# A change to a kernel

A Trainium2 kernel in raw Bass. Each change is traced through the code before it is run; then its result is given, and at the end why.

## The inputs

From the reference program:

~~~python
kernel_name = 'mk_cond_resid_d2_seqx_r2_5c0246'
~~~

The reference program's inputs, by name, type and shape:

~~~text
x: float32 [64, 128, 512]
cond_1024: float32 [64, 512]
L0_cond_W_f: float32 [512, 512]
L0_cond_b_f: float32 [512]
L0_cond_W_i: float32 [512, 512]
L0_cond_b_i: float32 [512]
L0_cond_W_h: float32 [512, 512]
L0_cond_b_h: float32 [512]
L1_cond_W_z: float32 [512, 512]
L1_cond_U_z: float32 [512, 512]
L1_cond_C_z: float32 [512, 512]
L1_cond_b_z: float32 [512]
L1_cond_W_r: float32 [512, 512]
L1_cond_U_r: float32 [512, 512]
L1_cond_C_r: float32 [512, 512]
L1_cond_b_r: float32 [512]
L1_cond_W: float32 [512, 512]
L1_cond_U: float32 [512, 512]
L1_cond_C: float32 [512, 512]
L1_cond_b: float32 [512]
~~~

## The kernel

This version passes the check below. Parts that the changes do not touch are left out, as marked.

~~~python
from contextlib import ExitStack
import concourse.bass as bass
from concourse import mybir
# ... lines 4 to 9 stand in the diff
AX = mybir.AxisListType
P = 128
KT = 4
B = 64
T = 128
NCH = 16
BC = B // NCH
TC = T // NCH
# ... lines 18 to 23 stand in the diff
JOINT = T - 2 * TC
LAST = (3, 6, 7)
PRODUCTS = ((0, 0), (1, 0), (0, 1))
def build(nc, x, cond, w1, b1, w2, u2, c2, b2, out):
    ctx = ExitStack()
    with ctx:
        def sb(name, n, dt=F32):
# ... lines 31 to 61 stand in the diff
        hn, Hst = two_each[0:2], two_each[2:4]
        xbuf = [raw01[:, 2048:4096], ST[:, 0:2048], raw01[:, 0:2048]]
        HL, RL = (sb(n, 2 * KT * B, F16)[:, :].rearrange("p (e s b) -> p e s b", e=KT, s=2) for n in ("HL", "RL"))
        hhi, hlo, rhi, rlo = HL[:, :, 0], HL[:, :, 1], RL[:, :, 0], RL[:, :, 1]
# ... lines 66 to 73 stand in the diff
            return d_x[c % 3], 16 * (c // 3 + (c % 3 > 0))
        def by_k(a):
            return a.rearrange("p (k n) -> p k n", k=KT)
# ... lines 77 to 92 stand in the diff
        s_ones, s_mask, s_lzero = sem("ones"), sem("mask"), sem("lzero")
# ... lines 94 to 111 stand in the diff
        s_rh, s_pr, s_zh, s_pz, s_ch, s_pc = (sem(n) for n in ("r_high", "prer_", "z_high", "prez_", "c_high", "preh_"))
        s_r, s_rhi, s_rf, s_rlo = (sem(n) for n in ("r", "rhi", "rf_", "rlo"))
        s_zc, s_z, s_zch, s_hh, s_t1 = (sem(n) for n in ("zc_", "z", "zch", "hh", "t1_"))
        s_hhi, s_H, s_hlo, s_hn, s_y = (sem(n) for n in ("hhi", "H", "hlo", "hn_", "y"))
        def pair_order(q):
            if q == 0:
                return ((0, 0), (0, 1), (1, 0), (1, 1), (2, 0), (2, 1))
# ... lines 119 to 128 stand in the diff
        def emptied(i):
# ... lines 130 to 135 stand in the diff
                e.wait_ge(*emptied(place[group] - 8))
        def slot(n):
            return slice((n % 2) * 512, (n % 2 + 1) * 512)
        def segments(n):
# ... lines 140 to 170 stand in the diff
        @block.sync
        def _(sp):
            def load_w1(i):
                g, half = W1_ORDER[i]
                sp.dma_start(half256(stage_k(g), half), half256(by_k(staged[g]), half)).then_inc(d_w1[i], 16)
            def load_stage(n):
                sp.dma_start(stage_at(n), staged[n]).then_inc(d_stage[n], 16)
            load_w1(0)
            for i, k in enumerate((0, 2)):
                sp.dma_start(xbuf[0][:, k * 512:(k + 2) * 512], x[0][:, k * 512:(k + 2) * 512]).then_inc(d_x0[i], 16)
            load_w1(1)
            sp.dma_start(B1, b1).then_inc(d_b1, 16)
            for i in range(2, 6):
                load_w1(i)
            sp.dma_start(CT, cond).then_inc(d_cond, 16)
# ... lines 186 to 194 stand in the diff
                    if c + 2 < NCH:
                        sp.wait_ge(s_px, 2 * c)
                        sp.dma_start(xbuf[(c + 2) % 3], x[c + 2]).then_inc(d_x[(c + 2) % 3], 16)
# ... lines 198 to 231 stand in the diff
                    sp.wait_ge(s_y, TC * (j + 1))
                    sp.dma_start(out[j], raw[j % 4]).then_inc(d_out[j % 4], 16)
                    if j + 4 < NCH:
                        sp.wait_ge(d_out[j % 4], 16 * (j // 4 + 1))
                        load_x1(j + 4)
                else:
                    for i, tt in enumerate(LAST):
                        a = LAST[i - 1] + 1 if i else 0
                        sp.wait_ge(s_y, TC * j + tt + 1)
                        sp.dma_start(out[j].rearrange("p (t n) -> p t n", t=TC)[:, a:tt + 1],
                                     YL[:, a:tt + 1].rearrange("p t e b -> p t (e b)")).then_inc(d_last[tt], 16)
            for j in range(NCH - 5, NCH - 1):
                sp.wait_ge(d_out[j % 4], 16 * (j // 4 + 1))
            for tt in LAST:
                sp.wait_ge(d_last[tt], 16)
        @block.scalar
        def _(act):
# ... lines 249 to 255 stand in the diff
                act.activation(XS[:, 0, 0, k:k + 2], by_k(xbuf[0])[:, k:k + 2], ACT.Copy).then_inc(s_x0hi, 1)
            for i in range(1, 6):
                w1_hi(i)
            def x_hi(c):
                act.wait_ge(*x_landed(c))
# ... lines 261 to 275 stand in the diff
                    e = n % KT
                    if n == 0:
                        act.wait_ge(d_b1, 16)
                    act.wait_ge(s_mm[0], n + 1)
# ... lines 280 to 315 left out
            for q in range(NQ):
# ... lines 317 to 324 left out
                if q < NQ - 1:
# ... lines 326 to 353 stand in the diff
                    act.wait_ge(s_pr, 2 * t + h + 1)
                    act.activation(two(rg, h), two(rg, h), ACT.Sigmoid).then_inc(s_r, 1)
                act.wait_ge(s_pz, t + 1)
                act.activation(zc, zg, ACT.Sigmoid, scale=-1.0).then_inc(s_zc, 1)
# ... lines 358 to 362 left out
                if t >= 2:
# ... lines 364 to 375 stand in the diff
            dve.memset(Hst[1], 0.0).then_inc(s_Hzero, 1)
# ... lines 377 to 383 stand in the diff
                dve.wait_ge(s_x0hi, i + 1)
                dve.tensor_tensor(XS[:, 0, 1, k:k + 2], by_k(xbuf[0])[:, k:k + 2], XF[:, 0, 0, k:k + 2],
                                  ALU.subtract).then_inc(s_x0lo, 1)
# ... lines 387 to 426 left out
            def finish(q):
# ... lines 428 to 435 left out
                if h == 0 and c >= 2:
                    dve.wait_ge(d_x1d[c % 2], 16 * (c // 2))
                dve.wait_ge(s_scanh, 2 * q + 2)
                dve.wait_ge(s_px, q + 1)
                o = x1c[c % 2].rearrange("p (j r t) -> p r j t", j=NCH, t=TC)[:, h * 8:(h + 1) * 8]
                g, v = (w.rearrange("p (r j t) -> p r j t", r=8, j=NCH) for w in (Gb[q % 2], Eb))
                dve.tensor_tensor(o, g, v, ALU.add).then_inc(s_x1, 1)
# ... lines 443 to 481 stand in the diff
                dve.wait_ge(s_cmm, C_ORDER.index(g) + 1)
                for e in range(KT):
# ... lines 484 to 544 stand in the diff
                w = 2 * B if joint else B
# ... lines 546 to 558 stand in the diff
                j, tt = divmod(t, TC)
# ... lines 560 to 598 left out
                dve.tensor_tensor(Hn, t1, zc, ALU.add).then_inc(s_H, 1)
                if t < T - 1:
                    dve.wait_ge(s_hhi, 2 * t + 2)
                    dve.wait_ge(s_H, t + 1)
                    dve.tensor_tensor(hlo, Hn, hhi, ALU.subtract).then_inc(s_hlo, 1)
# ... lines 604 to 609 stand in the diff
                              raw[(NCH - 1) % 4].rearrange("p (c e b t) -> p t e c b", c=NCH, e=KT, t=TC)[:, TC - 1],
                              hn[(T - 1) % 2].rearrange("p e (c b) -> p e c b", c=NCH), ALU.add).then_inc(s_y, 1)
        @block.tensor
        def _(pe):
# ... lines 614 to 617 left out
            def condition(g):
                b, n = bank("v", g), C_STAGE[g]
                s = stage_k(n)
                pe.wait_ge(d_cond, 16)
                pe.wait_ge(d_stage[n], 16)
                wait_bank(pe, "v", g)
                for e in range(KT):
                    for k in range(KT):
                        op = pe.matmul(ps[b][:, e * B:(e + 1) * B], s[:, k, e * P:(e + 1) * P], CT[:, k, :],
                                       start=k == 0, stop=k == KT - 1)
# ... lines 628 to 635 stand in the diff
                    wait_bank(pe, g, 2 * q + a)
                    for n in range(12):
                        (wp, xp), k = PRODUCTS[n // KT], n % KT
                        if c == 0 and a == 0:
                            if n == 0:
                                pe.wait_ge(s_w1hi, 3 * h + g + 1)
                            if n == KT:
                                pe.wait_ge(s_w1lo, 3 * h + g + 1)
# ... lines 644 to 647 left out
                        if c and h == 0 and i == 0 and n == 0:
# ... lines 649 to 683 stand in the diff
                for kk in (0, 1):
                    if s_hi is not None:
# ... lines 686 to 696 stand in the diff
                per = 2 * B if joint else B
                split = banks[0] != banks[1]
                for e in range(KT):
                    for k in range(KT):
# ... lines 701 to 707 stand in the diff
            for t in range(T):
                fill = fills_of_step(t)
                joint = t < JOINT
                if t == 0:
                    for b in range(5):
                        pe.wait_ge(*emptied(max(m for m in range(len(groups)) if m % 8 == b)))
# ... lines 714 to 735 left out
                for item in fill[LOOK:]:
                    project(*item)
        @block.gpsimd
        def _(pool):
            pool.memset(MK, 1.0).then_inc(s_ones, 1)
# ... lines 741 to 752 stand in the diff
                if t:
                    pool.wait_ge(s_H, t)
                else:
# ... lines 756 to 776 stand in the diff
# ... lines 777 to 779 left out
    tile = lambda w: np.ascontiguousarray(w.reshape(KT, P, 512).transpose(1, 0, 2).reshape(P, KT * 512))
    bias = lambda *b: np.ascontiguousarray(np.stack([v.reshape(KT, P) for v in b]).transpose(2, 0, 1))
# ... lines 782 to 803 left out
~~~

## The check

Each version is built for the chip and then run in the instruction-level simulator with its race detector on. The run must end, and the outputs must be finite and agree with the reference within bounds. A version can fail by a data race, a semaphore race, a deadlock, NaN or inf, wrong values, a read of memory that it has not written, or a refusal by the build. The simulator fills memory that was never written with NaN and refuses most reads of bytes that still belong to an earlier tile.

## Change 1, to the kernel above

~~~diff
--- before.py
+++ after.py
@@ -4,6 +4,7 @@
 F32 = mybir.dt.float32
 F32R = mybir.dt.float32r
 F16 = mybir.dt.float16
+BF16 = mybir.dt.bfloat16
 I32 = mybir.dt.int32
 ALU = mybir.AluOpType
 ACT = mybir.ActivationFunctionType
@@ -18,6 +19,9 @@
 NQ = 2 * NCH
 EPS = 1e-8
 HS = 2.0 ** 14
+EXPONENT = 0x7F800000
+FLOOR = 2.0 ** -90
+EARLY = NCH - 2
 LOOK = 4
 FILL = 18
 WARM = 14
@@ -31,31 +35,40 @@
             return ctx.enter_context(nc.sbuf_tensor(name, [P, n], dt))
         def sem(name):
             return ctx.enter_context(nc.semaphore(name))
+        w2d = nc.dram_tensor("w2_scratch", [3, P, 2 * KT * 512], F16, kind="Internal").ap()
         x1d = nc.dram_tensor("x1_scratch", [NCH, P, NCH, KT * TC * BC], F32, kind="Internal").ap()
-        W = sb("W", 2 * 3 * KT * 512, F32R)[:, :].rearrange("p (h g k n) -> p h g k n", h=2, g=3, k=KT)
+        w_at = -(-nc.sbuf_base // 32) * 32
+        W = sb("W", 3 * 2 * KT * 512, F32R)[:, :].rearrange("p (g h k n) -> p g h k n", g=3, h=2, k=KT)
+        WF = W.bitcast(F32)
+        xs_at = -(-nc.sbuf_base // 32) * 32
         XS = sb("XS", 2 * 2 * KT * 512, F32R)[:, :].rearrange("p (s h k n) -> p s h k n", s=2, h=2, k=KT)
-        XF, WF = XS.bitcast(F32), W.bitcast(F32)
-        U = sb("U", 2 * 3 * KT * 512, F16)[:, :].rearrange("p (h g k n) -> p h g k n", h=2, g=3, k=KT)
+        XF = XS.bitcast(F32)
+        U = sb("U", 3 * 2 * KT * 512, F16)[:, :].rearrange("p (g h k n) -> p g h k n", g=3, h=2, k=KT)
+        def over(name, offset, n, dt=F32):
+            return nc.alloc_sbuf_tensor_at(name, [P, n], dt, offset=offset)[:, :]
         raw01 = sb("raw01", 2 * 2048)
         AR = sb("AR", 16640)
-        raw = [raw01[:, 0:2048], raw01[:, 2048:4096], AR[:, 12288:14336], AR[:, 14336:16384]]
+        stage = [AR[:, 12288:14336], AR[:, 14336:16384]]
+        raw = [stage[0], raw01[:, 0:2048], raw01[:, 2048:4096], over("raw3", xs_at + 8192, 2048)]
         x1c = [AR[:, 0:2048], AR[:, 2048:4096]]
         Fb = [AR[:, 4096:5120], AR[:, 5120:6144]]
         Ib = [AR[:, 6144:7168], AR[:, 7168:8192]]
         Gb = [AR[:, 8192:9216], AR[:, 9216:10240]]
         Eb = AR[:, 10240:11264]
         MK = AR[:, 11264:11776]
-        stage = [AR[:, 12288:14336], AR[:, 14336:16384]]
-        XP = [AR[:, 6144 * i:6144 * (i + 1)].rearrange("p (g e n) -> p g e n", g=3, e=KT) for i in range(2)]
-        YL = AR[:, 0:2048].rearrange("p (t e b) -> p t e b", t=TC, e=KT)
+        W2 = over("W2", w_at, 12288, F16).rearrange("p (i h k n) -> p i h k n", i=3, h=2, k=KT)
+        XB = [a.rearrange("p (h k n) -> p h k n", h=2, k=KT) for a in (stage[1].bitcast(F16), over("XB1", xs_at, 4096, F16))]
+        XP = [a.rearrange("p (g e n) -> p g e n", g=3, e=KT) for a in (over("XP0", w_at + 24576, 6144), AR[:, 0:6144])]
+        YL = AR[:, 6144:8192].rearrange("p (t e b) -> p t e b", t=TC, e=KT)
+        junk = sb("junk", 1024, BF16)[:, :]
         Lb = sb("Lb", 8 * 129)[:, :]
         Ls = Lb.rearrange("p (s t) -> p s t", t=129)
         CT = sb("CT", KT * B)[:, :].rearrange("p (k b) -> p k b", k=KT)
         B1 = sb("B1", 12)[:, :].rearrange("p (g e) -> p g e", g=3)
         B2 = sb("B2", 12)[:, :].rearrange("p (g e) -> p g e", g=3)
         V = sb("V", 12 * B)[:, :].rearrange("p (g e b) -> p g e b", g=3, e=KT)
-        am, mx, ag = sb("am", 6), sb("mx", 4), sb("ag", 4)
-        ee, er, su, du = sb("ee", 4), sb("er", 4), sb("su", 4), sb("du", 4)
+        mx, ag, ee, er, up, dn = (sb(n, 8) for n in ("mx", "ag", "ee", "er", "up", "dn"))
+        xm, dx1 = sb("xm", NQ), sb("dx1", 6)
         ST = sb("ST", 10 * KT * B)
         (rg, zg, hg, rf, zc, t1, *two_each) = [ST[:, i * KT * B:(i + 1) * KT * B].rearrange("p (e b) -> p e b", e=KT)
                                                for i in range(10)]
@@ -66,8 +79,11 @@
         ps = [ctx.enter_context(nc.psum_tensor(f"ps{i}", [P, 512], F32)) for i in range(8)]
         W1F, W1I, W1H, UZ, UR, UH, CR, CZ, WR, WZ, CH, WH = range(12)
         staged = [*w1, *u2, c2[1], c2[0], w2[1], w2[0], c2[2], w2[2]]
+        STAGE = {W1F: 0, W1I: 1, WR: 0, WZ: 1, WH: 0, UZ: 1, UR: 0, UH: 1, CR: 0, CZ: 1, CH: 0}
+        SPLIT = (WR, WZ, WH, UZ, UR, UH)
+        X1A, X1B = 6, 7
         def stage_at(n):
-            return x1c[0] if n in (W1H, CH) else stage[0] if n == WH else stage[n % 2]
+            return x1c[0] if n == W1H else stage[STAGE[n]]
         def stage_k(n):
             return stage_at(n).rearrange("p (k n) -> p k n", k=KT)
         def x_landed(c):
@@ -77,16 +93,23 @@
         def half256(a, half):
             return a[:, :, half * 256:(half + 1) * 256]
         W1_ORDER = [(g, half) for half in range(2) for g in range(3)]
-        C_ORDER = (1, 0, 2)
-        C_STAGE = {1: CR, 0: CZ, 2: CH}
+        C_ORDER = (1, 2, 0)
+        C_STAGE = {1: CR, 2: CH, 0: CZ}
+        C_PAIR = {25: 1, 28: 2, 29: 0}
         W2_ORDER = (1, 0, 2)
-        W2_STAGE = {1: WR, 0: WZ, 2: WH}
+        def split_place(r):
+            return U[:, r] if r < 3 else U[:, SPLIT[r] - UZ]
+        def scale(i):
+            return slice(i, i + 1)
         d_w1 = [sem(f"d_w1_{i}") for i in range(6)]
         d_x0 = [sem("d_x0_0"), sem("d_x0_1")]
         d_x = [sem(f"d_x_{i}") for i in range(3)]
         d_b1, d_cond, d_b2 = sem("d_b1"), sem("d_cond"), sem("d_b2")
         d_stage = {n: sem(f"d_stage_{n}") for n in range(3, 12)}
+        d_w2s = [sem(f"d_w2s_{i}") for i in range(3)]
+        d_w2 = [sem(f"d_w2_{i}") for i in range(3)]
         d_x1d = [sem("d_x1d_0"), sem("d_x1d_1")]
+        d_x1e = sem("d_x1e")
         d_x1r = [sem(f"d_x1r_{i}") for i in range(4)]
         d_out = [sem(f"d_out_{i}") for i in range(4)]
         d_last = {tt: sem(f"d_last_{tt}") for tt in LAST}
@@ -94,18 +117,18 @@
         s_hzero, s_Hzero = sem("hl_zero"), sem("h_zero")
         s_w1hi, s_w1lo, s_x0hi, s_x0lo = sem("w1hi"), sem("w1lo"), sem("x0hi"), sem("x0lo")
         s_xhi, s_xlo = sem("xhi"), sem("xlo")
-        s_umax, s_mx, s_uall, s_uexp, s_ufloor, s_udown, s_urec, s_uup = (sem(n) for n in (
-            "u_max", "u_mx", "u_all", "u_exp", "u_floor", "u_down", "u_rec", "u_up"))
-        s_uhi, s_ulo = sem("uhi"), sem("ulo")
+        s_max, s_all, s_exp, s_inv, s_up, s_dn = (sem(n) for n in ("max", "all", "exp", "inv", "up", "dn"))
+        s_xm, s_dx1 = sem("x1_abs"), sem("dx1")
+        s_shi, s_slo = sem("split_hi"), sem("split_lo")
         s_mm = [sem(f"mm{g}") for g in range(3)]
         s_sig = [sem("sig_f"), sem("sig_i")]
         s_gs, s_fe, s_ni, s_lnf, s_lng = (sem(n) for n in ("gs", "fe", "ni", "ln_f", "ln_g"))
         s_scanl, s_arg, s_expl, s_exps = (sem(n) for n in ("scan_l", "arg", "exp_l", "exp_s"))
         s_s, s_scanh, s_h0, s_px, s_x1 = (sem(n) for n in ("s", "scan_h", "h0", "plus_x", "x1"))
         s_cmm, s_v = sem("c_mm"), sem("v")
-        s_w2hi, s_w2lo = sem("w2hi"), sem("w2lo")
         s_ehi, s_elo = sem("early_hi"), sem("early_lo")
-        s_lasthi, s_lastlo, s_copy = sem("last_hi"), sem("last_lo"), sem("x1copy")
+        s_lasthi, s_lastlo = sem("last_hi"), sem("last_lo")
+        s_pa, s_xpa, s_pb, s_xpb = sem("prj_a"), sem("xp_a"), sem("prj_b"), sem("xp_b")
         s_x1hi, s_x1lo = sem("x1hi"), sem("x1lo")
         s_prj, s_xp = sem("prj"), sem("xp")
         s_R, s_Z, s_C = sem("R"), sem("Z"), sem("C")
@@ -119,10 +142,10 @@
             return ((0, 0), (1, 0), (0, 1), (1, 1), (2, 0), (2, 1))
         groups = []
         for q in range(NQ):
-            if q == NQ - 1:
-                groups.append(("v", 1))
+            if q in C_PAIR:
+                groups.append(("v", C_PAIR[q]))
             groups += [(g, 2 * q + a) for g, a in pair_order(q)]
-        groups += [("v", 0), ("v", 2)]
+        groups += [("a", i) for i in range(12)] + [("b", i) for i in range(3)]
         place = {group: i for i, group in enumerate(groups)}
         def bank(*group):
             return place[group] % 8
@@ -130,6 +153,8 @@
             kind, n = groups[i]
             if kind == "v":
                 return s_v, C_ORDER.index(n) + 1
+            if kind in ("a", "b"):
+                return (s_xpa, n + 1) if kind == "a" else (s_xpb, KT * (n + 1))
             return (s_ni if kind == 2 else s_sig[kind]), n + 1
         def wait_bank(e, *group):
             if place[group] >= 8:
@@ -140,31 +165,30 @@
             return range(4 * (n % 2), 4 * (n % 2) + 4)
         R, C, Z, PB = (0, 1), (2, 3), 4, (5, 6, 7)
         def fills(j, part=None):
-            order = ((0, 0), (0, 1), (1, 0)) if j == 0 else PRODUCTS
-            return [(j, part, g, e, n % KT, *order[n // KT], n) for g in W2_ORDER for e in range(KT) for n in range(3 * KT)]
+            return [(j, part, g, e, n % KT, *PRODUCTS[n // KT], n) for g in W2_ORDER for e in range(KT) for n in range(3 * KT)]
         def fills_of_step(t):
             j, tt = divmod(t, TC)
             todo = fills(NCH - 1, 0) if j == NCH - 2 else fills(NCH - 1, 1) if j == NCH - 1 else fills(j + 1)
             per = 2 * FILL if j == NCH - 1 else FILL
             return todo[per * tt:per * (tt + 1)]
         def number(j, part, g, e):
-            return 12 * (j + (part or 0)) + KT * W2_ORDER.index(g) + e
+            return 12 * (j - 1 + (part or 0)) + KT * W2_ORDER.index(g) + e
         def xp_ready(t, g):
             j, tt = divmod(t, TC)
             return number(j, 2 * tt // TC if j == NCH - 1 else None, g, KT - 1) + 1
-        def columns(part):
-            steps = TC if part is None else TC // 2
-            return slice((part or 0) * steps * B, ((part or 0) + 1) * steps * B)
-        def x1_cols(a, j, e, tag):
-            v = a.rearrange("p (t c b) -> p t c b", t=TC, c=NCH)
-            return v[:, :, 0:NCH - 1] if tag == "early" else v
-        def raw_cols(j, e, tag):
-            v = raw[j % 4].rearrange("p (c e b t) -> p e t c b", c=NCH, e=KT, t=TC)[:, e]
-            return v[:, :, 0:NCH - 1] if tag == "early" else v
-        def last_cols(a):
-            return a.rearrange("p k (t c b) -> p k t c b", t=TC, c=NCH)[:, :, :, NCH - 1]
-        def last_src(j):
-            return x1c[1][:, j * 128:(j + 1) * 128].rearrange("p (e b t) -> p e t b", e=KT, t=TC)
+        def steps_of(part):
+            return slice(0, TC) if part is None else slice(part * TC // 2, (part + 1) * TC // 2)
+        CE = EARLY * BC
+        def by_step(a, n):
+            return a.rearrange("p (n t) -> p t n", n=n)
+        def raw_e(j, e):
+            return raw[j % 4].rearrange("p (c e n) -> p e c n", c=NCH, e=KT)[:, e]
+        def xb_e(j, h, e):
+            return XB[j % 2][:, h, e].rearrange("p (c n) -> p c n", c=NCH)
+        def late_src(c):
+            return x1c[c % 2][:, 0:128].rearrange("p (e n) -> p e n", e=KT)
+        def late_dst(h, c):
+            return XB[0][:, h, :, c * 32:(c + 1) * 32]
         def two(a, h):
             return a[:, 2 * h:2 * h + 2]
         block = ctx.enter_context(nc.Block())
@@ -186,9 +210,10 @@
             sp.dma_start(B2, b2).then_inc(d_b2, 16)
             for c in (1, 2):
                 sp.dma_start(xbuf[c], x[c]).then_inc(d_x[c], 16)
+            sp.wait_ge(s_w1lo, 4)
+            load_stage(SPLIT[0])
             sp.wait_ge(s_w1lo, 5)
-            load_stage(UZ)
-            load_stage(UR)
+            load_stage(SPLIT[1])
             for q in range(NQ):
                 c, h = divmod(q, 2)
                 if h == 0 and c >= 1:
@@ -198,34 +223,42 @@
                     sp.wait_ge(s_x1, 2 * c)
                     sp.dma_start(x1d[:, :, c - 1, :].rearrange("j p n -> p j n"),
                                  x1c[(c - 1) % 2].rearrange("p (j n) -> p j n", j=NCH)).then_inc(d_x1d[(c - 1) % 2], 16)
-                if q in (10, 17, 24):
-                    g = (10, 17, 24).index(q)
-                    sp.wait_ge(s_ulo, KT * (g + 1))
-                    load_stage(UH + g)
-                if q == NQ - 2:
-                    sp.wait_ge(d_x1d[(NCH - 3) % 2], 16 * ((NCH - 3) // 2 + 1))
-                    sp.wait_ge(d_x1d[(NCH - 2) % 2], 16 * ((NCH - 2) // 2 + 1))
-                    sp.wait_ge(s_px, 2 * (NCH - 1))
-                    sp.dma_start(raw[0][:, 0:(NCH - 1) * 128].rearrange("p (c n) -> p c n", n=128),
-                                 x1d[0, :, 0:NCH - 1]).then_inc(d_x1r[0], 16)
+                if q >= 6 and q % 4 == 2 and (q - 6) // 4 < 6:
+                    r = (q - 6) // 4
+                    sp.wait_ge(s_slo, 2 * (r + 1))
+                    if r < 3:
+                        sp.dma_start(w2d[r].rearrange("p (h k n) -> p h k n", h=2, k=KT), U[:, r]).then_inc(d_w2s[r], 16)
+                    load_stage((*SPLIT[2:], CR, CZ)[r])
+                if q == 26:
+                    sp.wait_ge(s_cmm, 1)
                     load_stage(CH)
-                    sp.wait_ge(s_cmm, 1)
-                    load_stage(WR)
-            sp.wait_ge(s_cmm, 2)
-            load_stage(WZ)
+                if q == 2 * EARLY + 1:
+                    sp.wait_ge(s_cmm, 2)
+                    for c in (EARLY - 2, EARLY - 1):
+                        sp.wait_ge(d_x1d[c % 2], 16 * (c // 2 + 1))
+                    sp.dma_start(raw[0][:, 0:EARLY * 128].rearrange("p (c n) -> p c n", n=128),
+                                 x1d[0, :, 0:EARLY]).then_inc(d_x1r[0], 16)
+            def load_w2(i):
+                sp.wait_ge(d_w2s[i], 16)
+                sp.dma_start(W2[:, i], w2d[i].rearrange("p (h k n) -> p h k n", h=2, k=KT)).then_inc(d_w2[i], 16)
+            sp.wait_ge(s_mm[0], 4 * NCH)
+            load_w2(0)
+            load_w2(1)
+            sp.wait_ge(s_mm[1], 4 * NCH)
+            load_w2(2)
             sp.wait_ge(s_x1, NQ)
             sp.dma_start(x1d[:, :, NCH - 1, :].rearrange("j p n -> p j n"),
                          x1c[(NCH - 1) % 2].rearrange("p (j n) -> p j n", j=NCH)).then_inc(d_x1d[(NCH - 1) % 2], 16)
-            sp.wait_ge(s_w2lo, 1)
-            load_stage(WH)
             sp.wait_ge(s_px, NQ)
-            sp.dma_start(raw[1][:, 0:(NCH - 1) * 128].rearrange("p (c n) -> p c n", n=128),
-                         x1d[1, :, 0:NCH - 1]).then_inc(d_x1r[1], 16)
+            sp.wait_ge(d_x1d[0], 16 * (NCH // 2))
+            sp.wait_ge(d_x1d[1], 16 * (NCH // 2))
             def load_x1(j):
                 sp.dma_start(raw[j % 4], x1d[j].rearrange("p c n -> p (c n)")).then_inc(d_x1r[j % 4], 16)
-            sp.wait_ge(s_w2lo, 3)
-            sp.wait_ge(d_x1d[1], 16 * (NCH // 2))
+            load_x1(1)
+            sp.dma_start(raw[0][:, EARLY * 128:].rearrange("p (c n) -> p c n", n=128),
+                         x1d[0, :, EARLY:]).then_inc(d_x1e, 16)
             load_x1(2)
+            sp.wait_ge(s_mm[2], 4 * (NCH - 1))
             load_x1(3)
             for j in range(NCH):
                 if j < NCH - 1:
@@ -249,7 +282,7 @@
             def w1_hi(i):
                 g, half = W1_ORDER[i]
                 act.wait_ge(d_w1[i], 16)
-                act.activation(half256(W[:, 0, g], half), half256(stage_k(g), half), ACT.Copy).then_inc(s_w1hi, 1)
+                act.activation(half256(W[:, g, 0], half), half256(stage_k(g), half), ACT.Copy).then_inc(s_w1hi, 1)
             w1_hi(0)
             for i, k in enumerate((0, 2)):
                 act.wait_ge(d_x0[i], 16)
@@ -261,15 +294,39 @@
                 if c >= 2:
                     act.wait_ge(s_mm[2], 4 * (c - 1))
                 act.activation(XS[:, c % 2, 0], by_k(xbuf[c % 3]), ACT.Copy).then_inc(s_xhi, 1)
-            def early_hi(j):
-                act.wait_ge(d_x1r[j], 16)
-                act.wait_ge(s_mm[2], 4 * (NCH - 1 + j))
+            def magnitudes(r):
+                act.wait_ge(d_stage[SPLIT[r]], 16)
+                act.activation(split_place(r)[:, 0], stage_k(SPLIT[r]), ACT.Abs, accum_out=mx[:, scale(r)]).then_inc(s_max, 1)
+            def x1_magnitudes(q):
+                c, h = divmod(q, 2)
+                act.wait_ge(s_x1, q + 1)
+                if q:
+                    act.wait_ge(s_xm, q)
+                a = x1c[c % 2].rearrange("p (j r) -> p j r", j=NCH)[:, :, h * 64:(h + 1) * 64]
+                act.activation(junk.rearrange("p (j r) -> p j r", j=NCH), a, ACT.Abs, accum_out=xm[:, q:q + 1]).then_inc(s_xm, 1)
+            def split_hi(r, half):
+                k = slice(2 * half, 2 * half + 2)
+                act.wait_ge(s_up, r + 1)
+                if r >= 3:
+                    act.wait_ge(d_w2s[SPLIT[r] - UZ], 16)
+                act.activation(split_place(r)[:, 0, k], stage_k(SPLIT[r])[:, k], ACT.Copy, scale=up[:, scale(r)]).then_inc(s_shi, 1)
+            def early_hi():
+                act.wait_ge(d_x1r[0], 16)
+                act.wait_ge(s_cmm, 3)
+                act.wait_ge(s_up, X1A + 1)
                 for e in range(KT):
-                    act.activation(x1_cols(XS[:, j % 2, 0, e], j, e, "early"), raw_cols(j, e, "early"),
-                                   ACT.Copy).then_inc(s_ehi, 1)
-            def w2_hi(g):
-                act.wait_ge(d_stage[W2_STAGE[g]], 16)
-                act.activation(W[:, 0, g], stage_k(W2_STAGE[g]), ACT.Copy).then_inc(s_w2hi, 1)
+                    act.activation(xb_e(0, 0, e)[:, 0:EARLY], raw_e(0, e)[:, 0:EARLY], ACT.Copy,
+                                   scale=up[:, scale(X1A)]).then_inc(s_ehi, 1)
+            def x1_hi(j, e):
+                if e == 0:
+                    act.wait_ge(d_x1r[j % 4], 16 * (j // 4 + 1))
+                    if j == 1:
+                        act.wait_ge(s_mm[2], 4 * (NCH - 1))
+                    elif j == 2:
+                        act.wait_ge(s_pb, 3)
+                    else:
+                        act.wait_ge(s_prj, 12 * (j - 2))
+                act.activation(xb_e(j, 0, e), raw_e(j, e), ACT.Copy, scale=up[:, scale(X1B)]).then_inc(s_x1hi, 1)
             def sigmoids(q):
                 F, I = Fb[q % 2], Ib[q % 2]
                 for n in (2 * q, 2 * q + 1):
@@ -326,28 +383,26 @@
                     act.preload_act_table_set("sigmoid_and_others")
                 if h == 0 and c + 1 < NCH:
                     x_hi(c + 1)
-                i = q - 2
-                if 0 <= i < 21 and i % 7 >= 3:
-                    g, k = i // 7, i % 7 - 3
-                    if k == 0:
-                        act.wait_ge(s_uup, g + 1)
-                    act.activation(U[:, 0, g, k], stage_at(UZ + g)[:, k * 512:(k + 1) * 512], ACT.Copy,
-                                   scale=su[:, g:g + 1]).then_inc(s_uhi, 1)
-            early_hi(0)
+                r, s = divmod(q - 2, 4)
+                if 0 <= r < 6:
+                    if s == 0 and r < 3:
+                        magnitudes(r)
+                    if s in (1, 2):
+                        split_hi(r, s - 1)
+                if q >= 2:
+                    x1_magnitudes(q - 2)
+                if q == NQ - 2:
+                    early_hi()
             exps(NQ - 1)
             start_state(NQ - 1)
+            x1_magnitudes(NQ - 2)
+            x1_magnitudes(NQ - 1)
             act.preload_act_table_set("sigmoid_and_others")
-            def last_hi(j):
-                act.wait_ge(s_mm[2], 4 * (NCH - 1 + j))
-                act.activation(last_cols(XS[:, j % 2, 0]), last_src(j), ACT.Copy).then_inc(s_lasthi, 1)
-            act.wait_ge(s_mm[1], 4 * NCH)
-            w2_hi(1)
-            act.wait_ge(s_x1, NQ)
-            last_hi(0)
-            last_hi(1)
-            w2_hi(0)
-            w2_hi(2)
-            early_hi(1)
+            act.wait_ge(s_up, X1B + 1)
+            for c in (EARLY, EARLY + 1):
+                act.activation(late_dst(0, c), late_src(c), ACT.Copy, scale=up[:, scale(X1B)]).then_inc(s_lasthi, 1)
+            for e in range(KT):
+                x1_hi(1, e)
             for t in range(T):
                 j, tt = divmod(t, TC)
                 for h in range(2):
@@ -364,12 +419,7 @@
                     act.wait_ge(s_y, t - 1)
                 act.activation(hn[t % 2], Hst[t % 2], ACT.Copy, scale=1.0 / HS).then_inc(s_hn, 1)
                 if 2 <= tt < 6 and j + 2 < NCH:
-                    e = tt - 2
-                    if e == 0:
-                        act.wait_ge(d_x1r[(j + 2) % 4], 16 * ((j + 2) // 4 + 1))
-                        act.wait_ge(s_prj, 12 * (j + 1))
-                    act.activation(x1_cols(XS[:, j % 2, 0, e], j, e, ""), raw_cols(j + 2, e, ""),
-                                   ACT.Copy).then_inc(s_x1hi, 1)
+                    x1_hi(j + 2, tt - 2)
         @block.vector
         def _(dve):
             dve.memset(HL, 0.0).then_inc(s_hzero, 1)
@@ -377,7 +427,7 @@
             def w1_lo(i):
                 g, half = W1_ORDER[i]
                 dve.wait_ge(s_w1hi, i + 1)
-                dve.tensor_tensor(half256(W[:, 1, g], half), half256(stage_k(g), half), half256(WF[:, 0, g], half),
+                dve.tensor_tensor(half256(W[:, g, 1], half), half256(stage_k(g), half), half256(WF[:, g, 0], half),
                                   ALU.subtract).then_inc(s_w1lo, 1)
             w1_lo(0)
             for i, k in enumerate((0, 2)):
@@ -443,39 +493,40 @@
             def x_lo(c):
                 dve.wait_ge(s_xhi, c)
                 dve.tensor_tensor(XS[:, c % 2, 1], by_k(xbuf[c % 3]), XF[:, c % 2, 0], ALU.subtract).then_inc(s_xlo, 1)
-            def u_step(i):
-                g, s = divmod(i, 7)
-                n, c = UZ + g, slice(g, g + 1)
-                if s < 2:
-                    if s == 0:
-                        dve.wait_ge(d_stage[n], 16)
-                    dve.tensor_reduce(am[:, 2 * g + s:2 * g + s + 1], stage_at(n)[:, s * 1024:(s + 1) * 1024], AX.X, ALU.max,
-                                      apply_absolute_value=True).then_inc(s_umax, 1)
-                elif s == 2:
-                    dve.wait_ge(s_umax, 2 * g + 2)
-                    dve.tensor_tensor(mx[:, c], am[:, 2 * g:2 * g + 1], am[:, 2 * g + 1:2 * g + 2], ALU.max).then_inc(s_mx, 1)
-                    dve.wait_ge(s_uall, g + 1)
-                    dve.tensor_scalar(ee[:, c].bitcast(I32), ag[:, c].bitcast(I32), 0x7F800000, None,
-                                      ALU.bitwise_and).then_inc(s_uexp, 1)
-                    dve.wait_ge(s_uexp, g + 1)
-                    dve.tensor_scalar(er[:, c], ee[:, c], 2.0 ** -90, None, ALU.max).then_inc(s_ufloor, 1)
-                    dve.wait_ge(s_ufloor, g + 1)
-                    dve.tensor_scalar(du[:, c], er[:, c], 2.0 ** -28, None, ALU.mult).then_inc(s_udown, 1)
-                    dve.reciprocal(ee[:, c], er[:, c]).then_inc(s_urec, 1)
-                    dve.wait_ge(s_urec, g + 1)
-                    dve.tensor_scalar(su[:, c], ee[:, c], 2.0 ** 14, None, ALU.mult).then_inc(s_uup, 1)
-                else:
-                    k = s - 3
-                    if k == 0:
-                        dve.wait_ge(s_uup, g + 1)
-                    dve.wait_ge(s_uhi, KT * g + k + 1)
-                    dve.scalar_tensor_tensor(out=U[:, 1, g, k], in0=stage_at(n)[:, k * 512:(k + 1) * 512], scalar=su[:, c],
-                                             in1=U[:, 0, g, k], op0=ALU.mult, op1=ALU.subtract).then_inc(s_ulo, 1)
-            def early_lo(j):
+            def exponent(i):
+                c = scale(i)
+                dve.wait_ge(s_all, i + 1)
+                dve.tensor_scalar(ee[:, c].bitcast(I32), ag[:, c].bitcast(I32), EXPONENT, None, ALU.bitwise_and).then_inc(s_exp, 1)
+                dve.tensor_scalar(er[:, c].bitcast(I32), ag[:, c].bitcast(I32), EXPONENT, EXPONENT,
+                                  ALU.bitwise_and, ALU.bitwise_xor).then_inc(s_inv, 1)
+                dve.wait_ge(s_exp, i + 1)
+                f = 2.0 ** -14 / (HS if 3 <= i < 6 else 1)
+                dve.tensor_scalar(dn[:, c], ee[:, c], FLOOR, f, ALU.max, ALU.mult).then_inc(s_dn, 1)
+                dve.wait_ge(s_inv, i + 1)
+                dve.tensor_scalar(up[:, c], er[:, c], 2.0 / FLOOR, 2.0 ** 13, ALU.min, ALU.mult).then_inc(s_up, 1)
+            def u_largest(r):
+                dve.wait_ge(d_stage[SPLIT[r]], 16)
+                dve.tensor_reduce(mx[:, scale(r)], stage_at(SPLIT[r]), AX.X, ALU.max, apply_absolute_value=True).then_inc(s_max, 1)
+            def x1_largest(i, n):
+                dve.wait_ge(s_xm, n)
+                dve.tensor_reduce(mx[:, scale(i)], xm[:, 0:n], AX.X, ALU.max).then_inc(s_max, 1)
+            def x1_down(i):
+                dve.wait_ge(s_dn, i + 1)
+                dve.tensor_scalar(dx1[:, 3 * (i - X1A):3 * (i - X1A) + 3], dn[:, 0:3], dn[:, scale(i)], None, ALU.mult).then_inc(s_dx1, 1)
+            def split_lo(r, half):
+                k = slice(2 * half, 2 * half + 2)
+                dve.wait_ge(s_shi, 2 * r + half + 1)
+                dve.scalar_tensor_tensor(out=split_place(r)[:, 1, k], in0=stage_k(SPLIT[r])[:, k], scalar=up[:, scale(r)],
+                                         in1=split_place(r)[:, 0, k], op0=ALU.mult, op1=ALU.subtract).then_inc(s_slo, 1)
+            def early_lo():
                 for e in range(KT):
-                    dve.wait_ge(s_ehi, KT * j + e + 1)
-                    dve.tensor_tensor(x1_cols(XS[:, j % 2, 1, e], j, e, "early"), raw_cols(j, e, "early"),
-                                      x1_cols(XF[:, j % 2, 0, e], j, e, "early"), ALU.subtract).then_inc(s_elo, 1)
+                    dve.wait_ge(s_ehi, e + 1)
+                    dve.scalar_tensor_tensor(out=xb_e(0, 1, e)[:, 0:EARLY], in0=raw_e(0, e)[:, 0:EARLY], scalar=up[:, scale(X1A)],
+                                             in1=xb_e(0, 0, e)[:, 0:EARLY], op0=ALU.mult, op1=ALU.subtract).then_inc(s_elo, 1)
+            def x1_lo(j, e):
+                dve.wait_ge(s_x1hi, KT * (j - 1) + e + 1)
+                dve.scalar_tensor_tensor(out=xb_e(j, 1, e), in0=raw_e(j, e), scalar=up[:, scale(X1B)],
+                                         in1=xb_e(j, 0, e), op0=ALU.mult, op1=ALU.subtract).then_inc(s_x1lo, 1)
             def add_b2(g):
                 if g == C_ORDER[0]:
                     dve.wait_ge(d_b2, 16)
@@ -484,61 +535,87 @@
                     op = dve.tensor_scalar(V[:, g, e], ps[bank("v", g)][:, e * B:(e + 1) * B], B2[:, g, e:e + 1], None, ALU.add)
                     if e == KT - 1:
                         op.then_inc(s_v, 1)
-            def w2_lo(g):
-                dve.wait_ge(s_w2hi, W2_ORDER.index(g) + 1)
-                dve.tensor_tensor(W[:, 1, g], stage_k(W2_STAGE[g]), WF[:, 0, g], ALU.subtract).then_inc(s_w2lo, 1)
-            def last_lo(j):
-                dve.wait_ge(s_lasthi, j + 1)
-                dve.tensor_tensor(last_cols(XS[:, j % 2, 1]), last_src(j), last_cols(XF[:, j % 2, 0]),
-                                  ALU.subtract).then_inc(s_lastlo, 1)
             for q in range(NQ):
                 c, h = divmod(q, 2)
-                if q == NQ - 1:
-                    add_b2(1)
                 if h == 1 and c + 1 < NCH:
                     x_lo(c + 1)
+                if q in C_PAIR:
+                    add_b2(C_PAIR[q])
+                r, s = divmod(q - 2, 4)
+                if s == 1 and 0 <= r < 6:
+                    exponent(r)
+                if q == NQ - 2:
+                    x1_largest(X1A, 2 * EARLY)
                 gates(q)
                 candidate(2 * q)
-                if 0 <= q - 2 < 21 and (q - 2) % 7 < 3:
-                    u_step(q - 2)
-                if 0 <= q - 3 < 21 and (q - 3) % 7 >= 3:
-                    u_step(q - 3)
+                if s == 0 and 3 <= r < 6:
+                    u_largest(r)
+                if s in (2, 3) and 0 <= r < 6:
+                    split_lo(r, s - 2)
                 if q:
                     hidden(q - 1)
+                if q == NQ - 2:
+                    exponent(X1A)
+                    x1_down(X1A)
+                if q == NQ - 1:
+                    early_lo()
                 scan_logs(q)
                 candidate(2 * q + 1)
                 if q:
                     finish(q - 1)
-            early_lo(0)
             hidden(NQ - 1)
             finish(NQ - 1)
-            last_lo(0)
-            dve.wait_ge(s_mm[2], 4 * NCH)
-            w2_lo(1)
-            last_lo(1)
-            add_b2(0)
-            add_b2(2)
-            w2_lo(0)
+            def evacuate_a(n):
+                g, e = W2_ORDER[n // KT], n % KT
+                dve.wait_ge(s_pa, n + 1)
+                dve.wait_ge(s_v, 3)
+                if n == 0:
+                    dve.wait_ge(s_dx1, 1)
+                dve.scalar_tensor_tensor(out=XP[0][:, g, e].rearrange("p (t n) -> p t n", t=TC)[:, :, 0:CE],
+                                         in0=by_step(ps[bank("a", n)][:, 0:CE * TC], CE), scalar=dx1[:, n // KT:n // KT + 1],
+                                         in1=V[:, g, e, 0:CE].unsqueeze(1).to_broadcast([P, TC, CE]),
+                                         op0=ALU.mult, op1=ALU.add).then_inc(s_xpa, 1)
+            def evacuate_b(n):
+                g, e = W2_ORDER[n // KT], n % KT
+                dve.wait_ge(s_pb, n // KT + 1)
+                if n == 0:
+                    dve.wait_ge(s_dx1, 2)
+                dve.scalar_tensor_tensor(out=XP[0][:, g, e].rearrange("p (t n) -> p t n", t=TC)[:, :, CE:],
+                                         in0=by_step(ps[bank("b", n // KT)][:, e * 64:(e + 1) * 64], B - CE),
+                                         scalar=dx1[:, 3 + n // KT:4 + n // KT],
+                                         in1=V[:, g, e, CE:].unsqueeze(1).to_broadcast([P, TC, B - CE]),
+                                         op0=ALU.mult, op1=ALU.add).then_inc(s_xpb, 1)
+            for n in range(4):
+                evacuate_a(n)
+            x1_largest(X1B, NQ)
+            for n in (4, 5):
+                evacuate_a(n)
+            exponent(X1B)
+            x1_down(X1B)
+            for i, c in enumerate((EARLY, EARLY + 1)):
+                dve.wait_ge(s_lasthi, i + 1)
+                dve.scalar_tensor_tensor(out=late_dst(1, c), in0=late_src(c), scalar=up[:, scale(X1B)],
+                                         in1=late_dst(0, c), op0=ALU.mult, op1=ALU.subtract).then_inc(s_lastlo, 1)
+            for n in range(6, 12):
+                evacuate_a(n)
+            for n in range(12):
+                evacuate_b(n)
+            for e in range(KT):
+                x1_lo(1, e)
             def evacuate(j, part, g, e):
                 i = number(j, part, g, e)
-                cols = columns(part)
-                n = (cols.stop - cols.start) // B
-                if j == 0:
-                    if i == 0:
-                        dve.wait_ge(s_copy, 2)
-                        dve.wait_ge(s_lastlo, 2)
-                        dve.wait_ge(d_x1d[1], 16 * (NCH // 2))
-                    dve.wait_ge(s_v, C_ORDER.index(g) + 1)
+                tt = steps_of(part)
+                n = tt.stop - tt.start
+                if i == 0:
+                    dve.wait_ge(d_x1d[0], 16 * (NCH // 2))
+                    dve.wait_ge(d_x1d[1], 16 * (NCH // 2))
+                    dve.wait_ge(s_lasthi, 2)
                 dve.wait_ge(s_prj, i + 1)
-                dve.tensor_tensor(XP[j % 2][:, g, e, cols].rearrange("p (t b) -> p t b", b=B),
-                                  ps[PB[i % 3]][:, 0:n * B].rearrange("p (t b) -> p t b", b=B),
-                                  V[:, g, e].unsqueeze(1).to_broadcast([P, n, B]), ALU.add).then_inc(s_xp, 1)
-            for g in W2_ORDER:
-                if g == 0:
-                    w2_lo(2)
-                for e in range(KT):
-                    evacuate(0, None, g, e)
-            early_lo(1)
+                gi = W2_ORDER.index(g)
+                dve.scalar_tensor_tensor(out=XP[j % 2][:, g, e].rearrange("p (t n) -> p t n", t=TC)[:, tt],
+                                         in0=by_step(ps[PB[i % 3]][:, 0:n * B], B), scalar=dx1[:, 3 + gi:4 + gi],
+                                         in1=V[:, g, e].unsqueeze(1).to_broadcast([P, n, B]),
+                                         op0=ALU.mult, op1=ALU.add).then_inc(s_xp, 1)
             def add_x(t, dst, b, g, es, s_high, s_done, count):
                 j, tt = divmod(t, TC)
                 joint = t < JOINT
@@ -546,13 +623,17 @@
                 src = ps[b][:, 0:len(es) * w].rearrange("p (e b) -> p e b", e=len(es))
                 xx = XP[j % 2][:, g, es[0]:es[-1] + 1, tt * B:(tt + 1) * B]
                 o = dst[:, es[0]:es[-1] + 1]
-                dve.wait_ge(s_xp, xp_ready(t, g))
-                op = dve.scalar_tensor_tensor(out=o, in0=src[:, :, 0:B], scalar=du[:, g:g + 1], in1=xx,
+                if j == 0:
+                    dve.wait_ge(s_xpa, KT * (W2_ORDER.index(g) + 1))
+                    dve.wait_ge(s_xpb, KT * (W2_ORDER.index(g) + 1))
+                else:
+                    dve.wait_ge(s_xp, xp_ready(t, g))
+                op = dve.scalar_tensor_tensor(out=o, in0=src[:, :, 0:B], scalar=dn[:, scale(3 + g)], in1=xx,
                                               op0=ALU.mult, op1=ALU.add)
                 if joint:
                     op.then_inc(s_high, 1)
                     dve.wait_ge(s_high, count)
-                    op = dve.scalar_tensor_tensor(out=o, in0=src[:, :, B:], scalar=du[:, g:g + 1], in1=o,
+                    op = dve.scalar_tensor_tensor(out=o, in0=src[:, :, B:], scalar=dn[:, scale(3 + g)], in1=o,
                                                   op0=ALU.mult, op1=ALU.add)
                 op.then_inc(s_done, 1)
             for t in range(T):
@@ -604,6 +685,8 @@
                 for jj, part, g, e, k, wp, xp, n in fill[LOOK:]:
                     if n == 11:
                         evacuate(jj, part, g, e)
+                if 3 <= tt < 7 and j + 2 < NCH:
+                    x1_lo(j + 2, tt - 3)
             dve.wait_ge(s_hn, T)
             dve.wait_ge(s_y, T - 1)
             dve.tensor_tensor(YL[:, TC - 1].rearrange("p e (c b) -> p e c b", c=NCH),
@@ -628,8 +711,8 @@
                 op.then_inc(s_cmm, 1)
             for q in range(NQ):
                 c, h = divmod(q, 2)
-                if q == NQ - 1:
-                    condition(1)
+                if q in C_PAIR:
+                    condition(C_PAIR[q])
                 for i, (g, a) in enumerate(pair_order(q)):
                     e = 2 * h + a
                     b = bank(g, 2 * q + a)
@@ -649,35 +732,55 @@
                             pe.wait_ge(s_xhi, c)
                         if c and h == 0 and i == 0 and n == 2 * KT:
                             pe.wait_ge(s_xlo, c)
-                        op = pe.matmul(ps[b][:, :], W[:, wp, g, k, e * P:(e + 1) * P], XS[:, c % 2, xp, k, :],
+                        op = pe.matmul(ps[b][:, :], W[:, g, wp, k, e * P:(e + 1) * P], XS[:, c % 2, xp, k, :],
                                        start=n == 0, stop=n == 11)
                     op.then_inc(s_mm[g], 1)
-            condition(0)
-            condition(2)
+            def second_weights(gi, wp, k, e):
+                return W2[:, gi, wp, k, e * P:(e + 1) * P]
+            for i in range(12):
+                e = i % KT
+                wait_bank(pe, "a", i)
+                for n in range(12):
+                    (wp, xp), k = PRODUCTS[n // KT], n % KT
+                    if e == 0 and n == 0:
+                        pe.wait_ge(d_w2[i // KT], 16)
+                    if i == 0 and n < KT:
+                        pe.wait_ge(s_ehi, n + 1)
+                    if i == 0 and n >= 2 * KT:
+                        pe.wait_ge(s_elo, k + 1)
+                    op = pe.matmul(ps[bank("a", i)][:, 0:CE * TC], second_weights(i // KT, wp, k, e), XB[0][:, xp, k, 0:CE * TC],
+                                   start=n == 0, stop=n == 11)
+                op.then_inc(s_pa, 1)
+            for i in range(12):
+                e = i % KT
+                if e == 0:
+                    wait_bank(pe, "b", i // KT)
+                for n in range(12):
+                    (wp, xp), k = PRODUCTS[n // KT], n % KT
+                    if i == 0 and n == 0:
+                        pe.wait_ge(s_lasthi, 2)
+                    if i == 0 and n == 2 * KT:
+                        pe.wait_ge(s_lastlo, 2)
+                    op = pe.matmul(ps[bank("b", i // KT)][:, e * 64:(e + 1) * 64], second_weights(i // KT, wp, k, e),
+                                   XB[0][:, xp, k, CE * TC:], start=n == 0, stop=n == 11)
+                if e == KT - 1:
+                    op.then_inc(s_pb, 1)
             def project(j, part, g, e, k, wp, xp, n):
                 i = number(j, part, g, e)
-                cols = columns(part)
                 if n == 0:
                     if i < 3:
                         pe.wait_ge(*emptied(max(m for m in range(len(groups)) if m % 8 == PB[i])))
                     else:
                         pe.wait_ge(s_xp, i - 2)
-                    if g == W2_ORDER[0] and e == 0 and part is None or part == 0 and g == W2_ORDER[0] and e == 0:
-                        if j < 2:
-                            pe.wait_ge(s_elo, KT * (j + 1))
-                            pe.wait_ge(s_lastlo, j + 1)
-                        else:
-                            pe.wait_ge(s_x1lo, KT * (j - 1))
-                    if j == 0 and e == 0:
-                        pe.wait_ge(s_w2hi, W2_ORDER.index(g) + 1)
-                if j == 0 and e == 0 and n == 2 * KT:
-                    pe.wait_ge(s_w2lo, W2_ORDER.index(g) + 1)
-                op = pe.matmul(ps[PB[i % 3]][:, 0:cols.stop - cols.start], W[:, wp, g, k, e * P:(e + 1) * P],
-                               XS[:, j % 2, xp, k, cols], start=n == 0, stop=n == 11)
+                    if g == W2_ORDER[0] and e == 0 and not part:
+                        pe.wait_ge(s_x1lo, KT * j)
+                x = XB[j % 2][:, xp, k]
+                if part is not None:
+                    x = x.rearrange("p (n t) -> p n t", t=TC)[:, :, steps_of(part)]
+                m = 512 if part is None else 256
+                op = pe.matmul(ps[PB[i % 3]][:, 0:m], second_weights(W2_ORDER.index(g), wp, k, e), x, start=n == 0, stop=n == 11)
                 if n == 11:
                     op.then_inc(s_prj, 1)
-            for item in fills(0):
-                project(*item)
             def recurrent_first(t, banks, g, S, s_hi):
                 joint = t < JOINT
                 per = 2 * B if joint else B
@@ -686,11 +789,11 @@
                         pe.wait_ge(s_hi, 2 * t + kk + (1 if S is RL else -1))
                     for e in range(KT):
                         for k in (2 * kk, 2 * kk + 1):
-                            for up in ((1,) if joint else (0, 1)):
+                            for uh in ((1,) if joint else (0, 1)):
                                 b = banks[e // 2]
                                 col = (e if banks[0] == banks[1] else e % 2) * per
-                                opens = kk == 0 and k == 0 and up == int(joint) and (e % 2 == 0 if banks[0] != banks[1] else e == 0)
-                                pe.matmul(ps[b][:, col:col + B], U[:, up, g, k, e * P:(e + 1) * P], S[:, k, 0],
+                                opens = kk == 0 and k == 0 and uh == int(joint) and (e % 2 == 0 if banks[0] != banks[1] else e == 0)
+                                pe.matmul(ps[b][:, col:col + B], U[:, g, uh, k, e * P:(e + 1) * P], S[:, k, 0],
                                           start=opens, stop=False, skip_group_check=True)
             def recurrent_second(t, banks, g, S, s_done):
                 joint = t < JOINT
@@ -701,7 +804,7 @@
                         b = banks[e // 2]
                         col = (e % 2 if split else e) * per
                         closes = k == KT - 1 and (e % 2 == 1 if split else e == KT - 1)
-                        op = pe.matmul(ps[b][:, col:col + per], U[:, 0, g, k, e * P:(e + 1) * P],
+                        op = pe.matmul(ps[b][:, col:col + per], U[:, g, 0, k, e * P:(e + 1) * P],
                                        S[:, k] if joint else S[:, k, 1], start=False, stop=closes, skip_group_check=True)
                         if closes:
                             op.then_inc(s_done, 1)
@@ -741,12 +844,9 @@
             pool.wait_ge(s_ones, 1)
             pool.memset(MK.rearrange("p (s t) -> p s t", t=T)[:, :, 0:1], 0.0).then_inc(s_mask, 1)
             pool.memset(Lb, 0.0).then_inc(s_lzero, 1)
-            for g in range(3):
-                pool.wait_ge(s_mx, g + 1)
-                pool.partition_all_reduce(ag[:, g:g + 1], mx[:, g:g + 1], P, bass.bass_isa.ReduceOp.max).then_inc(s_uall, 1)
-            pool.wait_ge(s_x1, NQ)
-            for j in (1, 0):
-                pool.tensor_copy(raw[j][:, (NCH - 1) * 128:], x1c[1][:, j * 128:(j + 1) * 128]).then_inc(s_copy, 1)
+            for i in range(8):
+                pool.wait_ge(s_max, i + 1)
+                pool.partition_all_reduce(ag[:, scale(i)], mx[:, scale(i)], P, bass.bass_isa.ReduceOp.max).then_inc(s_all, 1)
             for t in range(T):
                 j, tt = divmod(t, TC)
                 pool.wait_ge(s_zc, t + 1)
@@ -756,21 +856,15 @@
                     pool.wait_ge(s_Hzero, 1)
                 pool.tensor_tensor(zc, zc, Hst[(t + 1) % 2], ALU.mult).then_inc(s_zch, 1)
                 if t < T - 1:
-                    if j < 2 and tt == 0:
-                        pool.wait_ge(d_x1r[j], 16)
-                        pool.wait_ge(s_elo, KT * (j + 1))
-                        pool.wait_ge(s_copy, 2)
-                    if j >= 2 and tt == 0:
-                        pool.wait_ge(s_x1lo, KT * (j - 1))
+                    if j == 0 and tt == 0:
+                        pool.wait_ge(s_elo, KT)
+                        pool.wait_ge(d_x1e, 16)
+                    if j >= 1 and tt == 0:
+                        pool.wait_ge(s_x1lo, KT * j)
                     pool.wait_ge(s_hn, t + 1)
                     v = raw[j % 4].rearrange("p (c e b t) -> p t e c b", c=NCH, e=KT, t=TC)[:, tt]
                     y = v if j < NCH - 1 else YL[:, tt].rearrange("p e (c b) -> p e c b", c=NCH)
                     pool.tensor_tensor(y, v, hn[t % 2].rearrange("p e (c b) -> p e c b", c=NCH), ALU.add).then_inc(s_y, 1)
-                if 2 <= tt < 6 and j + 2 < NCH:
-                    e = tt - 2
-                    pool.wait_ge(s_x1hi, KT * j + e + 1)
-                    pool.tensor_tensor(x1_cols(XS[:, j % 2, 1, e], j, e, ""), raw_cols(j + 2, e, ""),
-                                       x1_cols(XF[:, j % 2, 0, e], j, e, ""), ALU.subtract).then_inc(s_x1lo, 1)
 def kernel(**inputs):
     import numpy as np
     import concourse.bacc as bacc
~~~

### Trace

1. Hunks in order.
 - Constants: BF16, EXPONENT, FLOOR, EARLY=14.
 - Memory: W and U become g-major. New aliases are W2 and XP0 over W, and XB1 and raw3 over XS. XB0 lies on `stage[1]`, raw0 on `stage[0]`, XP1 on AR[0:6144], YL on AR[6144:8192]. New are junk, xm, dx1, up, dn and the DRAM w2d.
 - Stage slots, SPLIT, C_PAIR, semaphores, groups "a"/"b", and column order (c b t).
 - SP: new stage loads, w2d store and reload, x1 loads.
 - ACT: magnitudes, split_hi, early_hi, x1_hi, late halves.
 - DVE: exponent, splits, evacuate_a/b, x1_lo.
 - PE: conditions at q=25, 28, 29; a/b projections; fp16 weights.
 - Pool: eight all-reduces; copies and x1_lo removed.

2. Space in bytes per partition: W 49152, XS 32768, U 24576, raw01 16384, AR 66560, HL+RL 2048, junk 2048, Lb 4128, CT 1024, B1+B2 128 padded, V 3072, six smalls 192, xm 128, dx1 32, ST 10240. The sum is 212480. The Trainium skill's SBUF page gives about 208 KiB usable, 212992. That leaves 512 bytes; the starting `nc.sbuf_base` is not printed, so a small risk stays.

3. Are the W aliases safe? Each W g takes 16384 bytes. W2[0] and W2[1] cover g=0 and wait `s_mm[0]` at 64, the total of 4*16. W2[2] covers g=1 h=0 and waits `s_mm[1]` at 64. XP0 starts at 24576 and covers the rest through 49152; evacuate_a writes it after `s_pa`, which PE raises after all W matmuls. Matmuls complete in program order according to the Trainium skill's TensorE page. Closed.

4. XS aliases: XB1 is bytes 0..8192 (s=0,h=0) and raw3 is 8192..16384 (s=0,h=1). Slot s=0 was last used by chunk 14. Both writers wait `s_mm[2]` at 60, and kind 2 comes last in both pair orders, so chunk 14 is fully read. Chunk 15 uses s=1. Closed.

5. Stage slots. Slot 0 carries W1F, WR, WH, UR, CR, CH, raw0; slot 1 carries W1I, WZ, UZ, UH, CZ, XB0. WR waits w1lo 4 (index 3 is g=0, half 1), WZ waits 5. At q=6,10,14,18,22,26 SP waits slo 2,4,...,12, then loads WH, UZ, UR, UH, CR, CZ. Each wait retires the occupant of the same slot: at q=22, slo 10 retires UR, and CR goes to slot 0. CH waits cmm 1. raw0 waits cmm 2, which is CH by C_ORDER (1,2,0). XB0 waits cmm 3. All held.

6. U places: W2 splits r=0..2 go to U[:,0..2]; UZ, UR, UH reuse 0, 1, 2 after `d_w2s` of the same index. DVE's low half follows through `s_shi`. W2 index r matches W2_ORDER (1,0,2), and `dn[3+g]` matches U's g.

7. Could `s_max` be met by another increment? ACT raises it for r=0..2, DVE from r=3 at q=14. DVE has by then passed exponent(2) at q=11, which waits `s_all` 3 and so `s_max` 3. Ordered.

8. Scale values. ACT's accum is a sum of magnitudes, not a maximum. The exponent E of that sum gives up=2^14/E, so every scaled value stays below 2^15. With 2048 ordinary entries, values land near 16; the low half's error is about 2^-25, still far below it. `er` XOR gives 2/E, times 2^13 is 2^14/E; dn is E*2^-14. The product is one. FLOOR covers both consistently. The U rows have 2^-28, as HS=2^14 demands.

9. Cross-engine cycle at q=30? DVE x1_largest waits xm 28, raised by ACT at q=29 after finish(27) of DVE q=28. exponent(6) follows hidden(29), whose exps(29) ACT issues before early_hi, as far as the q-1 pattern shows (those lines are left out). early_hi's load is at SP q=29, needing store 13 at q=28. DVE's early_lo comes at q=31. `d_x1d[0]` at 112 cannot be met by store 14, issued only at q=30. No cycle.

10. x1c reuse: ACT reads half 2c+1 in iteration 2c+3; DVE overwrites in finish(2c+4), needing exps of ACT iteration 2c+5. Ordered. junk waits `s_xm`, so its rewrites are ordered too.

11. Banks. Groups number 192+3+12+3=210. "a" starts at 195: banks 3,4,5,6,7,0,1,2,3,4,5,6; "b" takes 7,0,1. a8 waits xpa 1, b0 waits a4. In b, each e starts after the previous one completes, so the Trainium skill's PSUM rule (start clears bits, not data) leaves earlier columns intact. DVE reads only after `s_pb`. Steps wait banks 0..4 emptied; PB waits a10, a11, b0.

12. Columns: XB has (c b t), 448 early columns with CE=56; `by_step` gives t then n, as XP needs. b has 64 columns, n=8, t=8. For the parts, x is [64,4], and the evacuation reads n=64, t=4. A moving operand with an extra dim matches the existing `S[:, k]` joint use, product 128.

13. Tail and steps: XP1's first write waits both `d_x1d` at 128 and `s_lasthi` 2; magnitudes ended with xm 32. x1_hi(jj) waits prj 12*(jj-2): jj=3 gives 12, the end of project(1); jj=15 gives 156, the end of project(13). jj=2 uses `s_pb` 3. project(j) waits x1lo 4j: the count for tile j. Pool's y waits 4j likewise; j=0 waits elo 4 and `d_x1e`. raw1 and raw2 load after `s_px` 32, when xbuf is dead. XP1 and YL are disjoint.

14. Forward reads: dx1 waits 1 then 2; `up` reaches DVE through shi, ehi, lasthi or x1hi, which ACT raised after `s_up`; W2 waits `d_w2`; DVE's exponent(7) waits Pool's last all-reduce, fed by xm 32. Nothing unwritten is read.

15. The riskiest new access is raw3/XB1 over live XS, closed by `s_mm[2]` at 60. Remaining doubt lies in the 512-byte margin and left-out lines. The forecast is a pass.

Verdict before the run: it passes the check (chance of passing: 80 in 100).

### Result

The version passed the check.

## Why change 1 passed

A near version failed with a data race:

~~~text
PsumBankConflict: PSUM bank conflict (core 0): DVE READ(ps7) and the earlier PE WRITE(ps7) both use PSUM bank 7, partitions 0-31, and nothing orders them: the earlier instruction is PE instruction #2549 and engine DVE is only synchronized with PE instructions through #2522.
Prior Instruction I-14159 :  PE Matmult out=[dt.float32@ps7_set+192:[[512, 128], [1, 64]]] in=[dt.float16@AR_set+30144:[[33280, 128], [1, 64]], dt.float16@W2_50_set+1408:[[12288, 128], [1, 128]]] start_tensor_calc=False stop_tensor_calc=False tile_size=(128, 128) tile_position=(0, 0) 
[cut]
~~~

From that version to this one:

~~~diff
--- before.py
+++ after.py
@@ -578,5 +578,5 @@
             def evacuate_b(n):
                 g, e = W2_ORDER[n // KT], n % KT
-                dve.wait_ge(s_pb, n + 1)
+                dve.wait_ge(s_pb, n // KT + 1)
                 if n == 0:
                     dve.wait_ge(s_dx1, 2)
@@ -764,5 +764,6 @@
                     op = pe.matmul(ps[bank("b", i // KT)][:, e * 64:(e + 1) * 64], second_weights(i // KT, wp, k, e),
                                    XB[0][:, xp, k, CE * TC:], start=n == 0, stop=n == 11)
-                op.then_inc(s_pb, 1)
+                if e == KT - 1:
+                    op.then_inc(s_pb, 1)
             def project(j, part, g, e, k, wp, xp, n):
                 i = number(j, part, g, e)
~~~

The easiest place to break is the late-column projection, where four PE groups share one PSUM bank. For "b" group 0, `bank("b", 0)` is place 207, so bank 7. PE fills columns `e * 64:(e + 1) * 64` for e = 0 to 3, 12 matmuls each, while DVE evacuates the same bank one e at a time.

This version raises `s_pb` only under `if e == KT - 1`. DVE waits `n // KT + 1`, so n = 0 to 3 all need the bank's last matmul. Reuse is closed too: `(s_xpb, KT * (n + 1))` demands all four reads.

The near version raised `s_pb` after every e and waited `n + 1`. Its message names a write at `ps7_set+192`, which is e = 3. The W2 offset 1408 = 2*512 + 384 gives wp = 0 and k = 2, and the AR offset 30144 = 28672 + 2*512 + 448 gives xp = 0, so this is the third matmul of that e. It lies 27 matmuls after the last one of e = 0, and 2549 - 2522 = 27. The unordered read is therefore likely `evacuate_b(0)`, released by the first increment. Its columns were finished, but its bank was not.

The rule comes from the message and the Trainium skill's PSUM page: two engines must be ordered by bank and quadrant, even at disjoint columns. The page says such a collision raises an error on the chip. Neither version has been run there.

The trace in hindsight. Step 11 came nearest: its banks, the 210 groups and the reuse waits all recount. It closed the read with "DVE reads only after `s_pb`", which is equally true of the near version. It did not use the once-per-bank increment, so the deciding reason is only half there. Step 15 ranked the XS overlay as riskiest instead.

Step 8 is false in "the low half's error is about 2^-25". For scaled values in [8, 16) the residual reaches 2^-8, and fp16 rounding of it reaches 2^-20; 2^-25 is only the subnormal floor. The scheme still holds.

The sum of 212480 bytes in step 2 recounts, and the pass settles the doubt over the 512-byte margin. Steps 9 and 10 rested partly on left-out lines about `exps`.

To carry over. When several matmul groups share a PSUM bank and quadrant, PE does not wait for the reader between them, and another engine drains the bank piece by piece, check that the semaphore the reader waits on is raised after the bank's last matmul, not after the piece's own columns.
